# A change to a kernel

A Trainium2 kernel in Tile for eight cores. Each change is traced through the code before it is run; then its result is given, and at the end why.

## The inputs

From the reference program:

~~~python
kernel_name = 'mk_adaln_d1_jaxref_r4_d02860'
~~~

The reference program's inputs, by name, type and shape, before any split over the cores:

~~~text
L0_attn_x: bfloat16 [32, 512, 256]
L0_attn_ln1_w: bfloat16 [256]
L0_attn_ln1_b: bfloat16 [256]
L0_attn_ln2_w: bfloat16 [256]
L0_attn_ln2_b: bfloat16 [256]
L0_attn_q_w: bfloat16 [256, 256]
L0_attn_q_b: bfloat16 [256]
L0_attn_k_w: bfloat16 [256, 256]
L0_attn_k_b: bfloat16 [256]
L0_attn_v_w: bfloat16 [256, 256]
L0_attn_v_b: bfloat16 [256]
L0_attn_o_w: bfloat16 [256, 256]
L0_attn_o_b: bfloat16 [256]
L0_attn_in_proj_w: bfloat16 [256, 1024]
L0_attn_conv_w: bfloat16 [512, 4]
L0_attn_conv_b: bfloat16 [512]
L0_attn_x_proj_w: bfloat16 [512, 48]
L0_attn_dt_w: bfloat16 [16, 512]
L0_attn_dt_b: bfloat16 [512]
L0_attn_A_log: bfloat16 [512, 16]
L0_attn_D_param: bfloat16 [512]
L0_attn_ssm_out_w: bfloat16 [512, 256]
L0_attn_mix_weight: bfloat16 [256]
L0_attn_ffn_w1: bfloat16 [256, 1024]
L0_attn_ffn_b1: bfloat16 [1024]
L0_attn_ffn_w2: bfloat16 [1024, 256]
L0_attn_ffn_b2: bfloat16 [256]
L0_ffn_base_w: bfloat16 [256, 256]
L0_ffn_base_b: bfloat16 [256]
L0_ffn_lora_A: bfloat16 [8, 256, 16]
L0_ffn_lora_B: bfloat16 [8, 16, 256]
L0_ffn_router_w: bfloat16 [8, 256]
L0_ffn_router_b: bfloat16 [8]
L0_c: bfloat16 [32, 256]
L0_wmod: bfloat16 [256, 1536]
~~~

## The kernel

This version passes the check below. Parts that the changes do not touch are left out, as marked.

~~~python
# ... lines 1 to 3 stand in the diff
BF = mybir.dt.bfloat16
F32 = mybir.dt.float32
ALU = mybir.AluOpType
ACT = mybir.ActivationFunctionType
ET = mybir.EngineType
NB = 4
S = 512
# ... lines 11 to 16 stand in the diff
def kernel(tc, ins, outs):
    nc = tc.nc
    K = Kern(tc, ins, outs)
    K.run()
def bc3(ex):
# ... lines 22 to 30 stand in the diff
                tc.sbuf_pool(name="s", bufs=2) as self.s, \
                tc.tile_pool(name="dr", bufs=2, space=bass.MemoryType.DRAM) as self.dr, \
                tc.psum_pool(name="pg", bufs=2) as self.pg, \
# ... lines 34 to 66 stand in the diff
        lg = nc.gpsimd.dma_start
        la = nc.scalar.dma_start
# ... lines 69 to 75 stand in the diff
        self.voff = {}
        off = 0
        def vec(name, key, n):
# ... lines 79 to 81 left out
            v = I[key]
            if len(v.shape) == 1:
                src = v[:].rearrange("(k p) -> p k", p=128)
            else:
                src = v[:, :].rearrange("(k p) m -> p k m", p=128)
                sl = sl.rearrange("p (k m) -> p k m", m=v.shape[1])
            with nc.allow_non_contiguous_dma(reason="vectors"):
                (la if key == "L0_attn_A_log" else ld)(out=sl, in_=src)
# ... lines 90 to 96 stand in the diff
        ld(out=self.inw[:], in_=I["L0_attn_in_proj_w"][:, :].rearrange("(k p) n -> p k n", p=128))
        vec("convb", "L0_attn_conv_b", 4)
# ... lines 99 to 110 left out
        self.kw = wload("kw", "L0_attn_k_w", 2, D, ld)
# ... lines 112 to 123 left out
        self.rows = self.wt("rows", [128, 3, D])
# ... lines 125 to 133 left out
        ld(out=self.rbb[:], in_=I["L0_ffn_router_b"][:].partition_broadcast(128))
        self.moew = self.wt("moew", [128, 2, 384])
        with nc.allow_non_contiguous_dma(reason="lora"):
            for k in range(2):
                ld(out=self.moew[:, k, 256:384].rearrange("p (e r) -> p e r", r=16),
# ... lines 139 to 146 stand in the diff
        o, n = self.voff[name]
        return self.vf[:, o + i:o + i + 1]
    def setup_early(self):
        nc = self.nc
        self.ident = self.wt("ident", [128, 128])
        nc.gpsimd.memset(self.ident[:], 1.0)
        nc.gpsimd.affine_select(self.ident[:], self.ident[:], pattern=[[1, 128]], compare_op=ALU.is_equal,
                                fill=0.0, base=0, channel_multiplier=-1)
        self.mhalf = self.wt("mhalf", [128, 4], F32)
        nc.gpsimd.memset(self.mhalf[:], -0.5)
        self.setup_loads()
        cs = self.wt("cs", [4, D])
        self.act(cs[:], self.c_nat[:], ACT.Silu)
        ps = self.gen([128, 2, 4], BF)
        for k in range(2):
# ... lines 162 to 168 stand in the diff
            self.mod_bc(b, 0, [("sa", 0), ("ca", 1)])
    def mod_bc(self, b, col, names):
        nc = self.nc
        ps = self.gen([128, 512])
        for i, (nm, j) in enumerate(names):
            for k in range(2):
                nc.tensor.matmul(ps[:, i * D:(i + 1) * D], self.scB[:, k, b, :], self.wmod[:, k, j * D:(j + 1) * D],
# ... lines 176 to 182 left out
    def setup_vec(self):
# ... lines 184 to 198 left out
        idx = self.wt("idx", [128, 1], mybir.dt.int32)
# ... lines 200 to 213 left out
        for j in range(2):
            for p in range(2):
                nc.vector.tensor_scalar(self.qbm[:, j, p:p + 1], self.v("qb", j), mk[:, p:p + 1], None, op0=ALU.mult)
                nc.vector.tensor_scalar(self.kbm[:, j, p:p + 1], self.v("kb", j), mk[:, p:p + 1], aug[:, p:p + 1],
                                        op0=ALU.mult, op1=ALU.add)
        self.Dd = self.wt("Dd", [128, 4, 128])
        for i in range(4):
# ... lines 221 to 228 stand in the diff
        alb = self.wt("alb", [128, D])
        nc.vector.tensor_copy(alb[:], al[:])
        nc.vector.tensor_scalar(e[:], al[:], -1.0, 1.0, op0=ALU.mult, op1=ALU.add)
# ... lines 232 to 234 left out
        nc.gpsimd.tensor_tensor(self.owa[:], self.ow[:], bc(alb[:], [128, 2, D], 1), op=ALU.mult)
        self.sowa = self.wt("sowa", [128, 4, D])
        nc.gpsimd.tensor_tensor(self.sowa[:], self.sow[:], bc(omb[:], [128, 4, D], 1), op=ALU.mult)
        yield
        vbB = self.wt("vbB", [128, 2, 128])
        vo, _ = self.voff["vb"]
        nc.vector.tensor_copy(vbB[:], bc(self.vst[:, vo:vo + 2], [128, 2, 128], 2))
# ... lines 242 to 248 stand in the diff
        yield
        for k in range(2):
            ps = self.gen([128, 264], BF)
            for o in range(2):
                nc.tensor.transpose(ps[:, o * 128:(o + 1) * 128], self.bw_nat[:, o, k * 128:(k + 1) * 128], self.ident[:])
            nc.vector.tensor_copy(self.moew[:, k, 0:256], ps[:, 0:256])
        self.rwT = self.wt("rwT", [128, 2, 8])
        ps = self.gen([128, 2, 8], BF)
        for k in range(2):
            nc.tensor.transpose(ps[:, k, :], self.rw_nat[:, k * 128:(k + 1) * 128], self.ident[0:8, 0:8])
        nc.vector.tensor_copy(self.rwT[:], ps[:])
        yield
        for b in range(NB):
            self.mod_bc(b, 0, [("ga", 2), ("gb", 5)])
# ... lines 263 to 269 stand in the diff
            nc.vector.tensor_scalar(t[:], t[:], 0.25, None, op0=ALU.max)
            nc.vector.tensor_tensor(t[:], t[:], sg[:], op=ALU.mult)
            yield
        self.cbT = self.wt("cbT", [128, 2, NB], F32)
        self.sbT = self.wt("sbT", [128, 2, NB], F32)
        for dst, j, add in ((self.sbT, 3, 0.0), (self.cbT, 4, 1.0)):
            ps = self.gen([128, 2, NB])
# ... lines 277 to 282 left out
    def stats(self, srcs):
        nc = self.nc
        n = len(srcs)
        bs = self.st("bs", [128, 4, 6], F32)
        mv = self.st("mv", [128, 4, 2], F32)
# ... lines 288 to 291 left out
        ve = self.st("ve", [128, 4], F32)
        nc.vector.tensor_scalar(ve[:, 0:n], mv[:, 0:n, 1], EPS, None, op0=ALU.add)
        rs = self.st("rs", [128, 4], F32)
# ... lines 295 to 298 left out
    def to_channels(self, xn, scale, bias, name, pad=0):
# ... lines 300 to 303 left out
        ps = self.gen([128, 2, S], BF)
# ... lines 305 to 310 left out
    def phase_a(self, b):
        nc = self.nc
        xt = self.xt[b] if b in self.xt else self.load_x(b)
        mv, rs = self.stats([xt[:, t, :] for t in range(4)])
        xh = self.st("xh", [128, 4, D])
        for t in range(4):
            self.normalise(xh[:, t, :], xt[:, t, :], mv, rs, t)
        yield
        h = self.st("h", [128, 4, D], bufs=2)
        self.h[b] = h
        nc.vector.tensor_tensor(xh[:], xh[:], bc(self.mod["ca"][:, b, :], [128, 4, D], 1), op=ALU.mult)
        nc.vector.tensor_tensor(h[:], xh[:], bc(self.mod["sa"][:, b, :], [128, 4, D], 1), op=ALU.add)
        yield
        mv, rs = self.stats([h[:, t, :] for t in range(4)])
        xn = self.st("xh", [128, 4, D])
        for t in range(4):
            self.normalise(xn[:, t, :], h[:, t, :], mv, rs, t)
        yield
        if b == 0:
            self.setup_vec()
        xnT = self.to_channels(xn, [self.v("ln1w", 0), self.v("ln1w", 1)], [self.v("ln1b", 0), self.v("ln1b", 1)],
                               "xnT", pad=3)
        yield
        self.xnT[b] = xnT
# ... lines 335 to 348 left out
    def phase_a_silu(self, b):
        nc = self.nc
        xnT = self.xnT[b]
        xc = self.st("xc", [128, 4, S])
        for m in range(4):
            ps = self.gen([128, S])
            i = 0
            for j in range(4):
                for k in range(2):
                    nc.tensor.matmul(ps[:], self.cw[:, j, k, m * 128:(m + 1) * 128], xnT[:, k, j:j + S],
                                     start=(i == 0), stop=(i == 7))
                    i += 1
            self.gated(xc, m, ps, self.v("convb", m), self.hcb[:, m:m + 1])
            yield
        self.xc[b] = xc
    def phase_a_z(self, b):
        nc = self.nc
        xnT = self.xnT[b]
        zs = self.st("zs", [128, 4, S])
        for m in range(4):
            ps = self.gen([128, S])
            for k in range(2):
                nc.tensor.matmul(ps[:], self.inw[:, k, 512 + m * 128:512 + (m + 1) * 128], xnT[:, k, 3:3 + S],
                                 start=(k == 0), stop=(k == 1))
            self.gated(zs, m, ps, None, None)
            yield
        self.zs[b] = zs
    def phase_a_dbc(self, b):
        nc = self.nc
        xc = self.xc[b]
        ps = self.gen([48, S])
        for k in range(4):
            nc.tensor.matmul(ps[:], self.xpw[:, k, :], xc[:, k, :], start=(k == 0), stop=(k == 3))
# ... lines 382 to 388 stand in the diff
        pB = self.gen([128, 4, 16])
        for t in range(4):
            for k in range(4):
                nc.tensor.matmul(pB[:, t, :], xc[:, k, t * 128:(t + 1) * 128], self.xpw[:, k, 16:32],
                                 start=(k == 0), stop=(k == 3))
        bT = self.st("bT", [128, 4, 16])
        self.act(bT[:], pB[:], ACT.Copy)
        self.bT[b] = bT
        self.dg[b] = []
        yield
    def phase_a_dg(self, b):
        nc = self.nc
        bT = self.bT[b]
        for g in range(4):
            dg = self.st("dg", [128, 4, 4, 128], bufs=DGB)
            for t in range(4):
                nc.gpsimd.affine_select(dg[:, t], bc(bT[:, t, g * 4:g * 4 + 4], [128, 4, 128], 2),
                                        pattern=[[0, 4], [1, 128]], compare_op=ALU.is_equal, fill=0.0,
                                        base=0, channel_multiplier=-1)
            self.dg[b].append(dg)
            yield
    def phase_a_dt(self, b):
        nc = self.nc
        self.dt[b] = dt = self.st("dt", [128, 4, S])
        for m in range(4):
            ps = self.gen([128, S])
            nc.tensor.matmul(ps[:], self.dtw[:, m * 128:(m + 1) * 128], self.dbc[b][0:16, :], start=True, stop=True)
# ... lines 416 to 422 stand in the diff
            nc.vector.tensor_tensor(u[:], self.xc[b][:, sl, :], self.dt[b][:, sl, :], op=ALU.mult)
            ps = self.gen([128, 4, 2, 128], BF)
# ... lines 425 to 431 stand in the diff
        nc = self.nc
        xnT = self.xnT[b]
        q = self.st("q", [128, 2, 2, S], bufs=1)
        kk = self.st("k", [128, 2, 2, S], bufs=1)
        for dst, w, bias in ((q, self.qw, self.qbm), (kk, self.kw, self.kbm)):
            for j in range(2):
                ps = self.gen([128, S])
# ... lines 439 to 441 left out
                for p in range(2):
                    self.act(dst[:, j, p, :], ps[:], ACT.Identity, scale=self.mk[:, p:p + 1],
                                         bias=bias[:, j, p:p + 1])
# ... lines 445 to 447 left out
        for t2 in range(2):
# ... lines 449 to 456 left out
        self.qkv[b] = (q, kk, va)
        yield
    def attention(self, b):
        nc = self.nc
        q, kk, va = self.qkv[b]
        an = self.st("an", [128, 4, D], bufs=1)
        for j in range(2):
            for p in range(2):
                for half in range(2):
                    ex = self.st("ex", [128, 2, 1280])
                    offs = [0, 512, 1024, 896]
# ... lines 468 to 474 stand in the diff
                                r = 32 * (half * 2 + i)
                                nc.tensor.matmul(pss[i][:, o:o + S - kb * 128], kk[r:r + 32, j, p, kb * 128:(kb + 1) * 128],
                                                 q[r:r + 32, j, p, kb * 128:S], start=True, stop=True,
                                                 tile_position=(r, 0))
                        for i in range(2):
                            self.act(ex[:, i, o0:o0 + wd], pss[i][:, 0:wd], ACT.Exp, scale=0.25)
                        yield
                    for sl in (ex[:, :, 896:1024].unsqueeze(2), bc3(ex)):
# ... lines 483 to 501 left out
        at = self.st("at", [128, 2, S], bufs=1)
        ps = self.gen([128, 2, S], BF)
# ... lines 504 to 507 left out
        self.at[b] = at
        yield
    def load_bc(self, b, n4):
        t = self.st("bcast", [128, 4, S])
        self.nc.sync.dma_start(out=t[:].rearrange("p n s -> p (n s)"),
                               in_=self.dbcd[b][n4 * 4:n4 * 4 + 4, :].flatten().partition_broadcast(128))
        return t
# ... lines 515 to 521 stand in the diff
            m = dp * 2 + i
            nc.tensor.matmul(y[:, i, :], self.Dd[:, m, :], xc[:, m, :], start=True, stop=False)
        for n in range(16):
            if n % 4 == 0:
                ct = self.load_bc(b, n // 4)
            da = self.st("da", [128, 2, S], F32, bufs=3)
            hh = self.st("hh", [128, 2, S], bufs=3)
# ... lines 529 to 539 stand in the diff
                nc.tensor.matmul(y[:, i, :], self.ident[:], g[:, i, :], start=False, stop=(n == 15))
            yield
        nc.vector.tensor_tensor(self.yT[b][:, dp * 2:dp * 2 + 2, :], y[:], zs[:, dp * 2:dp * 2 + 2, :], op=ALU.mult)
        yield
    def phase_c(self, b):
        nc = self.nc
        at, yT, h = self.at[b], self.yT[b], self.h[b]
        x1 = self.st("x1", [128, 4, D], bufs=1)
        xn = self.st("xh", [128, 4, D])
        for t2 in range(2):
# ... lines 550 to 561 left out
            mv, rs = self.stats([ps[:, i, :] for i in range(2)])
# ... lines 563 to 568 left out
    def phase_c_gelu(self, b):
        nc = self.nc
        x1, h2T = self.c1[b]
        gT = self.st("gT", [128, 8, S], bufs=1)
        for m in range(8):
            ps = self.gen([128, S])
            for k in range(2):
                nc.tensor.matmul(ps[:], self.w1[:, k, m * 128:(m + 1) * 128], h2T[:, k, :], start=(k == 0), stop=(k == 1))
            self.act(gT[:, m, :], ps[:], ACT.Gelu, bias=self.v("b1", m))
        self.gT[b] = gT
    def phase_c2(self, b):
# ... lines 580 to 586 stand in the diff
            for i in range(2):
                t = t2 * 2 + i
                o = ps[:, i, :]
                nc.tensor.matmul(o, self.ident[:], x1[:, t, :], start=True, stop=False)
                nc.tensor.matmul(o, self.ident[:], self.rows[:, 1, :], start=False, stop=False)
                for k in range(8):
                    nc.tensor.matmul(o, gT[:, k, t * 128:(t + 1) * 128], self.w2[:, k, :], start=False, stop=(k == 7))
# ... lines 594 to 597 left out
        mv, rs = self.stats([x3[:, t, :] for t in range(4)])
# ... lines 599 to 602 left out
        h3T = self.to_channels(xn, [self.cbT[:, 0, b:b + 1], self.cbT[:, 1, b:b + 1]],
                               [self.sbT[:, 0, b:b + 1], self.sbT[:, 1, b:b + 1]], "h2T")
        yield
        ps = self.gen([128, 4, 8])
# ... lines 607 to 616 left out
        nc.vector.tensor_tensor(lg[:], lg[:], mx[:, :, 0:1].to_broadcast([128, 4, 8]), op=ALU.subtract)
        we = self.st("we", [128, 4, 8], F32)
        self.act(we[:], lg[:], ACT.Exp)
        nc.vector.tensor_tensor(we[:], we[:], ge[:], op=ALU.mult)
        sm = self.st("sm", [128, 4], F32)
        nc.vector.reduce_sum(sm[:], we[:], axis=mybir.AxisListType.X)
        nc.vector.reciprocal(sm[:], sm[:])
# ... lines 624 to 738 stand in the diff
~~~

## The check

Each version is built for the chip and then run in the instruction-level simulator with its race detector on. The run must end, and the outputs must be finite and agree with the reference within bounds. A version can fail by a data race, a semaphore race, a deadlock, NaN or inf, wrong values, a read of memory that it has not written, or a refusal by the build. The simulator fills memory that was never written with NaN and refuses most reads of bytes that still belong to an earlier tile. Tile gives a tile its slot at its first write; tiles of one tag take their slots in the order in which the code first writes them, while other ready work may be reordered; a deadlock over slots is found when the kernel is built. The race detector takes semaphore waits and drains, with what follows from them, as order. Queue order serves between TensorE's matmuls and transposes, except in the row-tile case below; on another engine it does not order a compute instruction's write after an earlier compute instruction's read, whatever the distance. It also counts as data races, when nothing orders them, two engines on one PSUM bank and 32-partition quadrant, reads included; two matmuls from different row tiles of one tiling mode into one bank and quadrant; and two Pool instructions in which different Q7 cores both read or both write the same 16 partitions, the cores being counted from each operand's start partition. A wait on an engine's compute instruction covers its earlier compute instructions. Most reads of SBUF or PSUM bytes last written under another tensor's name are refused, padding included.

## Change 1, to the kernel above

~~~diff
--- before.py
+++ after.py
@@ -1,3 +1,6 @@
+from contextlib import nullcontext
+import einops
+import numpy as np
 import concourse.tile as tile
 import concourse.bass as bass
 from concourse import mybir
@@ -11,6 +14,12 @@
 D = 256
 EPS = 1e-5
 DGB = 4
+LEAD = 2.5
+SLACK = {}
+TABLE = {ACT.Exp: "exp", ACT.Tanh: "exp", ACT.Silu: "silu", ACT.Softplus: "softplus", ACT.Gelu: "gelu"}
+HOP = {("DVE", "DVE"): 127, ("ACT", "ACT"): 60, ("POOL", "POOL"): 60, ("PE", "PE"): 0, ("SP", "SP"): 0}
+CROSS = {"PE": 200, "ACT": 150, "DVE": 100, "POOL": 100, "SP": 100}
+LOOSE = {"th", "xh", "bs", "mv", "ve", "rs"}
 def input_shard_spec():
     m = ("core_a", "core_b", "hbm")
     return {"L0_attn_x": (m, None, None), "L0_c": (m, None)}
@@ -22,9 +31,342 @@
     return ex[:, :, 0:1152].rearrange("p h (a q) -> p h a q", q=128)[:, :, 0:9:4, :]
 def bc(ap, shape, axis):
     return ap.unsqueeze(axis).to_broadcast(shape)
+class Buf:
+    def __init__(self, tag, shape, dt, make, space, bufs, ordered):
+        self.tag, self.shape, self.dt, self.make, self.space = tag, list(shape), dt, make, space
+        self.bufs, self.ordered = bufs, ordered
+        self.real = None
+        self.writes, self.reads, self.ops = [], [], []
+        self.bank = {}
+        self.alloc_op = None
+        self.left = 0
+class View:
+    def __init__(self, buf, arr, pr, ops):
+        self.buf, self.arr, self.pr, self.ops = buf, arr, pr, ops
+    @property
+    def esize(self):
+        return 4 if self.buf.dt == F32 else 2
+    @property
+    def shape(self):
+        return [self.pr[1] - self.pr[0]] + list(self.arr.shape[1:])
+    def _new(self, arr, op, pr=None):
+        return View(self.buf, arr, pr or self.pr, self.ops + (op,))
+    def __getitem__(self, idx):
+        idx = idx if isinstance(idx, tuple) else (idx,)
+        p = idx[0]
+        a, b, _ = p.indices(self.pr[1] - self.pr[0])
+        return self._new(self.arr[(slice(None),) + idx[1:]], ("__getitem__", (idx,), {}),
+                         (self.pr[0] + a, self.pr[0] + b))
+    def rearrange(self, pat, **kw):
+        return self._new(einops.rearrange(self.arr, pat, **kw), ("rearrange", (pat,), kw))
+    def unsqueeze(self, i):
+        return self._new(np.expand_dims(self.arr, i), ("unsqueeze", (i,), {}))
+    def to_broadcast(self, shape):
+        return self._new(np.broadcast_to(self.arr, [1] + list(shape[1:])), ("to_broadcast", (shape,), {}))
+    def region(self):
+        return (self.pr[0], self.pr[1], int(self.arr.min()), int(self.arr.max()))
+    def free(self):
+        return int(np.prod(self.arr.shape))
+    def resolve(self):
+        ap = self.buf.real
+        assert ap is not None, self.buf.tag
+        for name, args, kw in self.ops:
+            ap = getattr(ap, name)(*args, **kw)
+        return ap
+class DramView:
+    def __init__(self, buf, ops=()):
+        self.buf, self.ops = buf, ops
+    def __getitem__(self, idx):
+        return DramView(self.buf, self.ops + (("__getitem__", (idx,), {}),))
+    def flatten(self):
+        return DramView(self.buf, self.ops + (("flatten", (), {}),))
+    def partition_broadcast(self, n):
+        return DramView(self.buf, self.ops + (("partition_broadcast", (n,), {}),))
+    def region(self):
+        return (0, 1, 0, 1)
+    esize = 2
+    resolve = View.resolve
+def hits(a, b):
+    return a[0] < b[1] and b[0] < a[1] and a[2] <= b[3] and b[2] <= a[3]
+class Op:
+    def __init__(self, idx, eng, name, args, kw):
+        self.idx, self.eng, self.name, self.args, self.kw = idx, eng, name, args, kw
+        self.deps, self.succ, self.allocs, self.bufs = set(), [], [], []
+        self.cost, self.lat, self.table, self.group, self.prio, self.lead = 0, 0, None, None, 0.0, LEAD
+        self.start = self.end = None
+class Engine:
+    def __init__(self, rec, eng):
+        self.rec, self.eng = rec, eng
+    def __getattr__(self, name):
+        return lambda *a, **kw: self.rec.record(self.eng, name, list(a), kw)
+class Recorder:
+    def __init__(self, nc):
+        self.nc = nc
+        self.ops, self.rings = [], {}
+        self.group = None
+        self.lead = LEAD
+        self.last_scan = None
+        self.extra = []
+        for attr, eng in (("tensor", "PE"), ("scalar", "ACT"), ("vector", "DVE"), ("gpsimd", "POOL"), ("sync", "SP")):
+            setattr(self, attr, Engine(self, eng))
+    def buf(self, tag, shape, dt, make, space, bufs, ordered=True):
+        b = Buf(tag, shape, dt, make, space, bufs, ordered)
+        if space == "D":
+            return DramView(b)
+        n = int(np.prod(shape[1:]))
+        return View(b, np.arange(n).reshape([1] + list(shape[1:])), (0, shape[0]), ())
+    def record(self, eng, name, args, kw, writes=None, reads=None, cost=None, lat=0):
+        op = Op(len(self.ops), eng, name, args, kw)
+        op.lead = self.lead
+        self.ops.append(op)
+        views = [a for a in list(args) + list(kw.values()) if isinstance(a, (View, DramView))]
+        if writes is None:
+            out = kw.get("out", args[0] if args else None)
+            writes = [out] if isinstance(out, (View, DramView)) else []
+            reads = [v for v in views if v is not out]
+        self.touch(op, reads, writes)
+        if cost is None:
+            self.price(op, writes, reads)
+        else:
+            op.cost, op.lat = cost, lat
+        if self.group and op.table:
+            op.group = self.group
+        return op
+    def touch(self, op, reads, writes):
+        i = op.idx
+        for v in reads:
+            b, r = v.buf, v.region()
+            for j, q in b.writes:
+                if hits(r, q):
+                    op.deps.add(j)
+        for v in writes:
+            b, r = v.buf, v.region()
+            if b.alloc_op is None and b.make is not None:
+                b.alloc_op = i
+                op.allocs.append(b)
+                if b.ordered:
+                    ring = self.rings.setdefault(b.tag, [])
+                    if len(ring) >= b.bufs:
+                        op.deps.update(ring[len(ring) - b.bufs].ops)
+                    ring.append(b)
+            if b.alloc_op is not None:
+                op.deps.add(b.alloc_op)
+            for j, q in b.writes + b.reads:
+                if hits(r, q):
+                    op.deps.add(j)
+            if b.space == "P" and op.eng == "PE":
+                for bank in range(r[2] * v.esize // 2048, r[3] * v.esize // 2048 + 1):
+                    if bank in b.bank:
+                        op.deps.add(b.bank[bank])
+                    b.bank[bank] = i
+        for v in reads:
+            v.buf.reads.append((i, v.region()))
+        for v in writes:
+            v.buf.writes.append((i, v.region()))
+        for v in reads + writes:
+            if not v.buf.ops or v.buf.ops[-1] != i:
+                v.buf.ops.append(i)
+                op.bufs.append(v.buf)
+        op.deps.discard(i)
+    def price(self, op, writes, reads):
+        o = writes[0]
+        n = o.free() if isinstance(o, View) else 0
+        name = op.name
+        psum = any(v.buf.space == "P" for v in reads + writes)
+        wide = psum or any(v.buf.dt == F32 for v in reads + writes)
+        if name == "dma_start":
+            op.cost = 600
+            nbytes = (o.pr[1] - o.pr[0]) * n * 2 if isinstance(o, View) else 16384
+            op.lat = 2000 + nbytes / 180
+        elif op.eng == "DVE":
+            if name == "tensor_tensor_scan":
+                op.cost = 50 + 2.083 * n
+            elif name in ("tensor_tensor",):
+                op.cost = 62 + n * (1.04 if wide else 0.53)
+            elif name == "tensor_copy" or name == "memset":
+                op.cost = 62 + n * (1.04 if psum else 0.53 if wide else 0.27)
+            elif name == "tensor_scalar":
+                op.cost = 62 + n * (1.04 if psum else 0.53 if wide else 0.27) + 60 * (sum(isinstance(a, View) for a in op.args) - 2)
+            elif name == "reciprocal":
+                op.cost = 62 + 14 * n if n < 64 else 62 + 8 * n
+            elif name == "bn_stats":
+                op.cost = 65 + 1.04 * 256
+            else:
+                op.cost = 75 + n
+        elif op.eng == "ACT":
+            op.table = TABLE.get(op.args[2])
+            ptrs = isinstance(op.kw.get("scale"), View) + isinstance(op.kw.get("bias"), View)
+            op.cost = n * 0.833 + (51 if reads[0].buf.space == "P" else 93) + 93 * ptrs
+        elif op.eng == "POOL":
+            if op.kw.get("op") == ALU.pow:
+                op.cost = 80 + 165 * n
+            elif name == "tensor_tensor":
+                op.cost = 75 + 1.95 * n
+            elif name == "memset":
+                op.cost = 40 + 0.5 * n
+            else:
+                op.cost = 105 + 0.92 * n
+        elif op.eng == "PE":
+            op.cost = max(0.5 * n, 60) + 4
+    def chain(self, op):
+        if self.last_scan is not None:
+            self.extra.append((self.last_scan, op.idx))
+        self.last_scan = op.idx
+    @staticmethod
+    def allow_non_contiguous_dma(reason=""):
+        return nullcontext()
+    def custom(self, eng, fn, reads, writes, cost, lat):
+        self.record(eng, fn, [], {}, writes=writes, reads=reads, cost=cost, lat=lat)
+    def schedule(self):
+        ops = self.ops
+        for op in ops:
+            for b in list(op.allocs):
+                if b.space != "P" or b.tag == "y":
+                    continue
+                for j, _ in b.writes:
+                    if ops[j].eng == "PE":
+                        op.deps.update(d for d in ops[j].deps if d < op.idx)
+                for j, _ in b.reads:
+                    for nb in list(ops[j].allocs):
+                        if nb.space == "S" and not nb.ordered:
+                            ops[j].allocs.remove(nb)
+                            op.allocs.append(nb)
+                    op.deps.update(d for d in ops[j].deps if d < op.idx)
+        for op in ops:
+            for d in op.deps:
+                ops[d].succ.append(op.idx)
+        pseudo = {a: b for a, b in self.extra}
+        for op in reversed(ops):
+            t = max([ops[s].prio for s in op.succ], default=0.0)
+            if op.idx in pseudo:
+                t = max(t, ops[pseudo[op.idx]].prio)
+            op.prio = t + op.cost * op.lead + op.lat
+        waiting = [len(op.deps) for op in ops]
+        for op in ops:
+            for b in op.bufs:
+                b.left += 1
+        ready = {e: [] for e in ("PE", "ACT", "DVE", "POOL", "SP")}
+        avail = [0.0] * len(ops)
+        for op in ops:
+            if not waiting[op.idx]:
+                ready[op.eng].append(op)
+        free = {e: 0.0 for e in ready}
+        taken = {}
+        table, group, gleft = None, None, 0
+        gsize = {}
+        for op in ops:
+            if op.group:
+                gsize[op.group] = gsize.get(op.group, 0) + 1
+        order = []
+        done = 0
+        force = False
+        while done < len(ops):
+            best = None
+            for e, rl in ready.items():
+                cand, when = None, None
+                te = free[e]
+                opts = []
+                for op in rl:
+                    if e == "ACT" and group and op.table and op.group != group and not force:
+                        continue
+                    t = max(avail[op.idx], te)
+                    ok = True
+                    for b in op.allocs:
+                        ring = taken.setdefault(b.tag, [])
+                        need = sum(x.tag == b.tag for x in op.allocs)
+                        for k in range(need):
+                            q = len(ring) + k - b.bufs
+                            if q < 0:
+                                continue
+                            old = ring[q] if q < len(ring) else None
+                            if old is None or old.left:
+                                ok = False
+                                break
+                            t = max(t, old.last + 60)
+                        if not ok:
+                            break
+                    if ok:
+                        opts.append((t, op))
+                if not opts:
+                    continue
+                t0 = min(t for t, _ in opts)
+                t, op = max(((t, o) for t, o in opts if t <= t0 + SLACK.get(e, 0)), key=lambda x: (x[1].prio, -x[1].idx))
+                if best is None or t < best[0]:
+                    best = (t, op)
+            if best is None and not force:
+                force = True
+                self.forced = getattr(self, "forced", 0) + 1
+                continue
+            force = False
+            if best is None:
+                msg = []
+                for e, rl in ready.items():
+                    for op in rl[:12]:
+                        msg.append((e, op.idx, op.name, [b.tag for b in op.allocs], [b.tag for b in op.bufs], op.group))
+                for tag, ring in taken.items():
+                    for b in ring[-b.bufs:]:
+                        if b.left:
+                            o = [ops[i] for i in b.ops if ops[i].start is None]
+                            msg.append(("held", tag, [(x.idx, x.eng, x.name, len(x.deps), sum(ops[d].start is None for d in x.deps), [c.tag for c in x.allocs], [c.tag for c in x.bufs], [(d, ops[d].eng, ops[d].name, [c.tag for c in ops[d].bufs]) for d in x.deps if ops[d].start is None][:2]) for x in o][:4]))
+                for b in taken["gen"][-4:]:
+                    o = [ops[i] for i in b.ops if ops[i].start is None]
+                    msg.append(("GEN", [(x.idx, x.eng, x.name, x.allocs and x.allocs[0].tag, x.group, [c.tag for c in x.bufs], [(d, ops[d].eng, ops[d].name, [c.tag for c in ops[d].bufs]) for d in x.deps if ops[d].start is None][:2]) for x in o][:4]))
+                raise RuntimeError("no operation can run: %s of %s\n%s\n%s" % (done, len(ops), "\n".join(map(str, msg)), group))
+            t, op = best
+            e = op.eng
+            cost = op.cost
+            if e == "ACT" and op.table:
+                if op.table != table:
+                    cost += 1290
+                    table = op.table
+                if op.group:
+                    if group is None:
+                        group, gleft = op.group, gsize[op.group]
+                    if op.group == group:
+                        gleft -= 1
+                        if not gleft:
+                            group = None
+            op.start, op.end = t, t + cost + op.lat
+            free[e] = t + cost
+            ready[e].remove(op)
+            order.append(op)
+            done += 1
+            for b in op.allocs:
+                taken.setdefault(b.tag, []).append(b)
+            for b in op.bufs:
+                b.left -= 1
+                b.last = max(getattr(b, "last", 0), op.end)
+            for s in op.succ:
+                o = ops[s]
+                lat = HOP.get((e, o.eng), CROSS[e])
+                avail[s] = max(avail[s], op.end + lat)
+                waiting[s] -= 1
+                if not waiting[s]:
+                    ready[o.eng].append(o)
+        self.order = order
+        return max(o.end for o in ops)
+    def issue(self):
+        nc = self.nc
+        engines = {"PE": nc.tensor, "ACT": nc.scalar, "DVE": nc.vector, "POOL": nc.gpsimd, "SP": nc.sync}
+        def res(a):
+            return a.resolve() if isinstance(a, (View, DramView)) else a
+        for op in self.order:
+            for b in op.allocs:
+                b.real = b.make()
+            if callable(op.name):
+                op.name()
+                continue
+            args = [res(a) for a in op.args]
+            kw = {k: res(a) for k, a in op.kw.items()}
+            if op.name == "dma_start":
+                with nc.allow_non_contiguous_dma(reason="layout"):
+                    engines[op.eng].dma_start(*args, **kw)
+            else:
+                getattr(engines[op.eng], op.name)(*args, **kw)
 class Kern:
     def __init__(self, tc, ins, outs):
-        self.tc, self.nc, self.ins, self.out = tc, tc.nc, ins, outs[0]
+        self.tc, self.ins, self.out = tc, ins, outs[0]
+        self.nc = self.rec = Recorder(tc.nc)
     def run(self):
         tc = self.tc
         with tc.sbuf_pool(name="w", bufs=1) as self.w, \
@@ -34,33 +376,24 @@
                 tc.psum_pool(name="psc", bufs=2) as self.psc, \
                 tc.psum_pool(name="pb", bufs=2) as self.pb, \
                 tc.psum_pool(name="py", bufs=1) as self.py:
-            with tc.block(schedule_with_timeline_sim=True):
-                self.body()
+            self.body()
+            print("planned", self.rec.schedule(), getattr(self.rec, "forced", 0))
+            with tc.manual_schedule():
+                self.rec.issue()
     def act(self, *a, **kw):
-        return self.gate(self.nc.scalar.activation(*a, **kw))
-    def gate(self, i):
-        if self.in_group:
-            for p in self.act_prev:
-                self.order(i, p)
-            self.act_prev = []
-            if self.act_gate is not None:
-                self.order(i, self.act_gate)
-            self.act_gate = i
-        else:
-            if self.act_gate is not None:
-                self.order(i, self.act_gate)
-            self.act_prev.append(i)
-        return i
-    def order(self, later, earlier):
-        self.tc.add_manual_dep(later.ins, earlier.ins.name,
-                               mybir.DependencyInfo(mybir.DependencyClass.NoSync, mybir.DependencyReason.DATA),
-                               reason="activation table order")
+        return self.nc.scalar.activation(*a, **kw)
+    def psum(self, pool, tag, shape, dt, bufs, ordered):
+        return self.rec.buf(tag, shape, dt, lambda: pool.tile(shape, dt, name=tag, tag=tag), "P", bufs, ordered)
     def gen(self, shape, dt=F32):
-        return self.pg.tile(shape, dt, name="gen", tag="gen")
-    def st(self, name, shape, dt=BF, bufs=None):
-        return self.s.tile(shape, dt, name=name, tag=name, bufs=bufs) if bufs else self.s.tile(shape, dt, name=name, tag=name)
+        return self.psum(self.pg, "gen", shape, dt, 2, False)
+    def st(self, name, shape, dt=BF, bufs=2, tag=None):
+        tag = tag or name
+        return self.rec.buf(tag, shape, dt, lambda: self.s.tile(shape, dt, name=name, tag=tag, bufs=bufs), "S", bufs,
+                            tag not in LOOSE)
     def wt(self, name, shape, dt=BF):
-        return self.w.tile(shape, dt, name=name, tag=name)
+        v = self.rec.buf(name, shape, dt, None, "S", 1)
+        v.buf.real = self.w.tile(shape, dt, name=name, tag=name)
+        return v
     def setup_loads(self):
         nc, I = self.nc, self.ins
         ld = nc.sync.dma_start
@@ -69,7 +402,7 @@
         self.xt = {0: self.load_x(0)}
         self.c_nat = self.wt("c_nat", [4, D])
         la(out=self.c_nat[:], in_=I["L0_c"][:, :])
-        self.wmod = self.s.tile([128, 2, 6 * D], BF, name="wmod", tag="every", bufs=1)
+        self.wmod = self.st("wmod", [128, 2, 6 * D], BF, bufs=1, tag="every")
         la(out=self.wmod[:], in_=I["L0_wmod"][:, :].rearrange("(k p) n -> p k n", p=128))
         self.NV = 98
         self.vst = self.wt("vst", [128, self.NV])
@@ -90,7 +423,7 @@
             off += n
         vec("ln1w", "L0_attn_ln1_w", 2)
         vec("ln1b", "L0_attn_ln1_b", 2)
-        self.convb_w = self.s.tile([128, 512, 4], BF, name="convbw", tag="gT", bufs=1)
+        self.convb_w = self.st("convbw", [128, 512, 4], BF, bufs=1, tag="gT")
         la(out=self.convb_w[:].rearrange("p d j -> p (d j)"),
            in_=I["L0_attn_conv_w"][:, :].flatten().partition_broadcast(128))
         self.inw = self.wt("inw", [128, 2, 1024])
@@ -139,8 +472,8 @@
                    in_=I["L0_ffn_lora_A"][:, k * 128:(k + 1) * 128, :].rearrange("e p r -> p e r"))
         self.lbw = self.wt("lbw", [128, D])
         ld(out=self.lbw[:], in_=I["L0_ffn_lora_B"][:, :, :].rearrange("e r o -> (e r) o"))
-    def load_x(self, b):
-        t = self.st("xin", [128, 4, D])
+    def load_x(self, b, tag="xin"):
+        t = self.st(tag, [128, 4, D], bufs=1)
         self.nc.sync.dma_start(out=t[:], in_=self.ins["L0_attn_x"][b, :, :].rearrange("(t p) d -> p t d", p=128))
         return t
     def v(self, name, i=0):
@@ -162,7 +495,7 @@
             nc.tensor.transpose(ps[:, k, :], cs[:, k * 128:(k + 1) * 128], self.ident[0:4, 0:4])
         self.scT = self.wt("scT", [128, 2, 4])
         nc.vector.tensor_copy(self.scT[:], ps[:])
-        self.scB = self.s.tile([128, 2, 4, 128], BF, name="scB", tag="x3", bufs=1)
+        self.scB = self.st("scB", [128, 2, 4, 128], BF, bufs=1, tag="x3")
         nc.vector.tensor_copy(self.scB[:], bc(self.scT[:], [128, 2, 4, 128], 3))
         self.mod = {k: self.wt("mod_" + k, [128, NB, D]) for k in ("sa", "ca", "ga", "gb")}
         for b in range(NB):
@@ -221,8 +554,8 @@
             nc.gpsimd.tensor_scalar(self.Dd[:, i, :], self.ident[:], self.v("Dp", i), 0.0, op0=ALU.mult, op1=ALU.add)
     def setup_late(self):
         nc = self.nc
-        e = self.s.tile([128, D], F32, name="al_e", tag="x1", bufs=1)
-        al = self.s.tile([128, D], F32, name="al", tag="an", bufs=1)
+        e = self.st("al_e", [128, D], F32, bufs=1, tag="x1")
+        al = self.st("al", [128, D], F32, bufs=1, tag="an")
         self.act(e[:], self.mixb[:], ACT.Exp, scale=-1.0)
         nc.vector.tensor_scalar(al[:], e[:], 1.0, None, op0=ALU.add)
         nc.vector.reciprocal(al[:], al[:])
@@ -242,7 +575,7 @@
         ps = self.gen([128, D])
         for k in range(2):
             nc.tensor.matmul(ps[:], vbB[:, k, :], self.owa[:, k, :], start=(k == 0), stop=(k == 1))
-        ob = self.s.tile([128, D], F32, name="ob", tag="an", bufs=1)
+        ob = self.st("ob", [128, D], F32, bufs=1, tag="an")
         nc.vector.tensor_tensor(ob[:], self.rows[:, 0, :], alb[:], op=ALU.mult)
         self.obias = self.wt("obias", [128, D])
         nc.vector.tensor_tensor(self.obias[:], ps[:], ob[:], op=ALU.add)
@@ -263,7 +596,7 @@
             yield
         for nm in ("ga", "gb"):
             t = self.mod[nm]
-            sg = self.s.tile([128, NB, D], BF, name="sg", tag="sg", bufs=1)
+            sg = self.st("sg", [128, NB, D], BF, bufs=1, tag="sg")
             nc.vector.tensor_scalar(sg[:], t[:], 0.0, 2.0, op0=ALU.is_ge, op1=ALU.mult)
             nc.vector.tensor_scalar(sg[:], sg[:], -1.0, None, op0=ALU.add)
             nc.vector.tensor_tensor(t[:], t[:], sg[:], op=ALU.mult)
@@ -382,7 +715,7 @@
         dbc = self.st("dbc", [48, S])
         self.act(dbc[:], ps[:], ACT.Copy)
         self.dbc[b] = dbc
-        dram = self.dr.tile([16, S], BF, name="dbcd", tag="dbcd")
+        dram = self.rec.buf("dbcd", [16, S], BF, lambda: self.dr.tile([16, S], BF, name="dbcd", tag="dbcd"), "D", 2)
         nc.sync.dma_start(out=dram[:, :], in_=dbc[32:48, :])
         self.dbcd[b] = dram
         yield
@@ -416,7 +749,7 @@
             self.act(dt[:, m, :], ps[:], ACT.Softplus, bias=self.v("dtb", m))
     def phase_a_u(self, b):
         nc = self.nc
-        uT = self.st("uT", [128, 4, S])
+        uT = self.st("uT", [128, 2, 4, 256])
         for mp in range(2):
             u = self.st("th", [128, 2, S])
             sl = slice(2 * mp, 2 * mp + 2)
@@ -425,7 +758,7 @@
             for i in range(2):
                 for t in range(4):
                     nc.tensor.transpose(ps[:, t, i, :], u[:, i, t * 128:(t + 1) * 128], self.ident[:])
-            self.act(uT[:, :, mp * 256:(mp + 1) * 256], ps[:].rearrange("p t i s -> p t (i s)"), ACT.Copy)
+            self.act(uT[:, mp], ps[:].rearrange("p t i s -> p t (i s)"), ACT.Copy)
             yield
         self.uT[b] = uT
     def phase_a_qkv(self, b):
@@ -468,7 +801,7 @@
                     for kbs in ((0,), (1, 3), (2,)):
                         o0 = offs[kbs[0]]
                         wd = sum(S - kb * 128 for kb in kbs)
-                        pss = [self.psc.tile([128, S], F32, name="sc", tag="sc") for i in range(2)]
+                        pss = [self.psum(self.psc, "sc", [128, S], F32, 2, True) for i in range(2)]
                         for kb in kbs:
                             o = offs[kb] - o0
                             for i in range(2):
@@ -515,7 +848,7 @@
     def scan_unit(self, b, dp):
         nc = self.nc
         xc, zs, dt, uT = self.xc[b], self.zs[b], self.dt[b], self.uT[b]
-        y = self.py.tile([128, 2, S], F32, name="y", tag="y")
+        y = self.psum(self.py, "y", [128, 2, S], F32, 1, True)
         if dp == 0:
             self.yT[b] = self.st("yT", [128, 4, S], bufs=1)
         for i in range(2):
@@ -529,11 +862,12 @@
             for i in range(2):
                 m = dp * 2 + i
                 self.act(da[:, i, :], dt[:, m, :], ACT.Exp, scale=self.A[:, m, n:n + 1])
-                bp = self.pb.tile([128, S], F32, name="bp", tag="bp")
+                bp = self.psum(self.pb, "bp", [128, S], F32, 2, True)
                 for t in range(4):
-                    nc.tensor.matmul(bp[:, t * 128:(t + 1) * 128], uT[:, t, m * 128:(m + 1) * 128],
+                    nc.tensor.matmul(bp[:, t * 128:(t + 1) * 128], uT[:, m // 2, t, (m % 2) * 128:(m % 2 + 1) * 128],
                                      self.dg[b][n // 4][:, t, n % 4, :], start=True, stop=True)
-                nc.vector.tensor_tensor_scan(hh[:, i, :], da[:, i, :], bp[:], 0.0, op0=ALU.mult, op1=ALU.add)
+                sc = nc.vector.tensor_tensor_scan(hh[:, i, :], da[:, i, :], bp[:], 0.0, op0=ALU.mult, op1=ALU.add)
+                self.rec.chain(sc)
             g = self.st("g", [128, 2, S], bufs=3)
             nc.gpsimd.tensor_tensor(g[:], hh[:], bc(ct[:, n % 4, :], [128, 2, S], 1), op=ALU.mult)
             for i in range(2):
@@ -580,7 +914,7 @@
         nc = self.nc
         x1, h2T = self.c1[b]
         gT = self.gT[b]
-        xres = self.load_x(b)
+        xres = self.load_x(b, "xr")
         x3 = self.st("x3", [128, 4, D], bufs=1)
         for t2 in range(2):
             ps = self.gen([128, 2, D])
@@ -624,115 +958,84 @@
         nc.vector.tensor_scalar(sm[:], sm[:], 2.0, None, op0=ALU.mult)
         nc.vector.tensor_tensor(we[:], we[:], bc(sm[:], [128, 4, 8], 2), op=ALU.mult)
         yield
+        ps = self.gen([128, 4, 128])
         for t in range(4):
-            if t % 2 == 0:
-                ob = self.st("obuf", [128, 2, D])
-            ps = self.gen([128, 384])
             for k in range(2):
-                nc.tensor.matmul(ps[:], h3T[:, k, t * 128:(t + 1) * 128], self.moew[:, k, :], start=(k == 0), stop=(k == 1))
-            axw = self.st("axw", [128, 128])
-            nc.vector.tensor_tensor(axw[:].rearrange("p (e r) -> p e r", r=16),
-                                    ps[:, 256:384].rearrange("p (e r) -> p e r", r=16),
-                                    bc(we[:, t, :], [128, 8, 16], 2), op=ALU.mult)
-            pt = self.gen([128, 128], BF)
-            nc.tensor.transpose(pt[:], axw[:], self.ident[:])
-            axT = self.st("axT", [128, 128])
-            self.act(axT[:], pt[:], ACT.Copy)
-            o = ps[:, 0:256]
-            nc.tensor.matmul(o, axT[:], self.lbw[:], start=False, stop=False, skip_group_check=True)
-            nc.tensor.matmul(o, self.ident[:], self.rows[:, 2, :], start=False, stop=True, skip_group_check=True)
-            tmp = self.st("tmp", [128, D])
-            nc.vector.tensor_tensor(tmp[:], o, self.mod["gb"][:, b, :], op=ALU.mult)
-            nc.vector.tensor_tensor(ob[:, t % 2, :], tmp[:], x3[:, t, :], op=ALU.add)
-            if t % 2:
-                self.gather(b, ob, t // 2)
-            yield
+                nc.tensor.matmul(ps[:, t, :], h3T[:, k, t * 128:(t + 1) * 128], self.moew[:, k, 256:384],
+                                 start=(k == 0), stop=(k == 1))
+        axw = self.st("axw", [128, 4, 128], bufs=1)
+        nc.vector.tensor_tensor(axw[:].rearrange("p t (e r) -> p t e r", r=16),
+                                ps[:].rearrange("p t (e r) -> p t e r", r=16),
+                                bc(we[:], [128, 4, 8, 16], 3), op=ALU.mult)
+        pt = self.gen([128, 4, 128], BF)
+        for t in range(4):
+            nc.tensor.transpose(pt[:, t, :], axw[:, t, :], self.ident[:])
+        axT = self.st("axT", [128, 4, 128], bufs=1)
+        self.act(axT[:], pt[:], ACT.Copy)
+        for t2 in range(2):
+            ob = self.st("obuf", [128, 2, D])
+            ps = self.gen([128, 2, D])
+            for i in range(2):
+                t = t2 * 2 + i
+                for k in range(2):
+                    nc.tensor.matmul(ps[:, i, :], h3T[:, k, t * 128:(t + 1) * 128], self.moew[:, k, 0:256],
+                                     start=(k == 0), stop=False)
+                nc.tensor.matmul(ps[:, i, :], axT[:, t, :], self.lbw[:], start=False, stop=False)
+                nc.tensor.matmul(ps[:, i, :], self.ident[:], self.rows[:, 2, :], start=False, stop=True)
+            nc.vector.tensor_tensor(ob[:], ps[:], bc(self.mod["gb"][:, b, :], [128, 2, D], 1), op=ALU.mult)
+            nc.vector.tensor_tensor(ob[:], ob[:], x3[:, t2 * 2:t2 * 2 + 2, :], op=ALU.add)
+            self.gather(b, ob, t2)
     def gather(self, b, ob, t2):
-        tc, nc = self.tc, self.nc
+        tc, rec = self.tc, self.rec
+        real = tc.nc
         ev = self.st("every", [128, 8, 2 * D], bufs=1)
-        with tc.collective(replica_groups=[list(range(8))], shared_outs=[ev[:]], sems=1) as cc:
-            (recv,) = cc.sems
-            cc.remote_dma_broadcast_einops(ev[:], ob[:].rearrange("p t d -> p (t d)"), remote_sem=recv,
-                                           repeat="R p f -> S p R f")
-            cc.wait_inc(recv, 16, acquire=[ev[:]])
+        def send():
+            o, v = ob[:].resolve(), ev[:].resolve()
+            with tc.collective(replica_groups=[list(range(8))], shared_outs=[v], sems=1) as cc:
+                (recv,) = cc.sems
+                cc.remote_dma_broadcast_einops(v, o.rearrange("p t d -> p (t d)"), remote_sem=recv,
+                                               repeat="R p f -> S p R f")
+                cc.wait_inc(recv, 16, acquire=[v])
+        rec.custom("POOL", send, [ob[:]], [ev[:]], 1500, 6000)
         for r in range(8):
-            nc.sync.dma_start(out=self.out[r * NB + b, t2 * 256:(t2 + 1) * 256, :].rearrange("(t p) d -> p t d", p=128),
-                              in_=ev[:, r, :].rearrange("p (t d) -> p t d", d=D))
+            def store(r=r):
+                real.sync.dma_start(
+                    out=self.out[r * NB + b, t2 * 256:(t2 + 1) * 256, :].rearrange("(t p) d -> p t d", p=128),
+                    in_=ev[:, r, :].resolve().rearrange("p (t d) -> p t d", d=D))
+            rec.custom("SP", store, [ev[:, r, :]], [], 600, 3000)
     def body(self):
-        nc = self.nc
-        self.in_group, self.act_prev, self.act_gate = False, [], None
-        self.h, self.ssm, self.qkv, self.at, self.yT, self.dbcd = {}, {}, {}, {}, {}, {}
+        self.h, self.qkv, self.at, self.yT, self.dbcd = {}, {}, {}, {}, {}
         self.xnT, self.xc, self.zs, self.dt, self.uT, self.bT, self.dbc = ({} for _ in range(7))
         self.c1, self.gT, self.dg = {}, {}, {}
-        self.setup_early()
         def run(g):
             for _ in g:
                 pass
-        def group(name, *fs):
-            self.in_group = True
-            self.gate(nc.scalar.preload_act_table_set(name))
-            for f, b in fs:
-                f(b)
-            self.gate(nc.scalar.preload_act_table_set("exp_and_others"))
-            self.in_group = False
-            yield
-        run(self.phase_a(0))
-        run(self.phase_a_silu(0))
-        run(self.phase_a_dbc(0))
-        run(group("softplus", (self.phase_a_dt, 0)))
-        run(self.phase_a_u(0))
-        run(self.phase_a_dg(0))
-        run(self.phase_a_z(0))
-        def chain(*gs):
-            for g in gs:
-                yield from g
-        def weave(*gs):
-            gs = list(gs)
-            while gs:
-                for g in list(gs):
-                    if next(g, "end") == "end":
-                        gs.remove(g)
-                    else:
-                        yield
-        def take(g, n):
-            for _ in range(n):
-                if next(g, "end") == "end":
-                    return
-                yield
+        def group(name, f, b):
+            self.rec.group = (name, b)
+            f(b)
+            self.rec.group = None
+        def phase_a(b):
+            run(self.phase_a(b))
+            run(self.phase_a_silu(b))
+            run(self.phase_a_dbc(b))
+            group("softplus", self.phase_a_dt, b)
+            run(self.phase_a_u(b))
+            run(self.phase_a_dg(b))
+            run(self.phase_a_z(b))
+        self.setup_early()
+        phase_a(0)
+        run(self.phase_a_qkv(0))
+        run(self.setup_late())
         for b in range(NB):
-            more = b + 1 < NB
-            at = self.attention(b)
-            parts = []
-            if b == 0:
-                parts += [self.phase_a_qkv(0), self.setup_late()]
-            if b:
-                parts += [self.phase_c(b - 1), take(at, 4), group("gelu_and_others", (self.phase_c_gelu, b - 1))]
-            else:
-                parts += [take(at, 4)]
-            if more:
-                parts += [self.phase_a(b + 1), take(at, 3), self.phase_a_silu(b + 1), self.phase_a_dbc(b + 1),
-                          take(at, 4), group("softplus", (self.phase_a_dt, b + 1)),
-                          weave(chain(self.phase_a_u(b + 1), self.phase_a_dg(b + 1), self.phase_a_z(b + 1)),
-                                *([self.phase_c2(b - 1)] if b else []))]
-            elif b:
-                parts += [weave(self.phase_c2(b - 1), take(at, 12))]
-            parts += [at]
-            if more:
-                parts += [self.phase_a_qkv(b + 1)]
-            bg = chain(*parts)
-            nbg = 33 + (9 if b == 0 else 0) + (15 if b else 0) + (27 if more else 0)
-            done, total, acc = 0, 34, 0
             for dp in range(2):
-                for _ in self.scan_unit(b, dp):
-                    done += 1
-                    while acc * total < done * nbg:
-                        acc += 1
-                        if next(bg, "end") == "end":
-                            acc = 10 ** 9
-            n = 0
-            for _ in bg:
-                n += 1
-            print("batch", b, "left over", n)
-        run(self.phase_c(NB - 1))
-        run(group("gelu_and_others", (self.phase_c_gelu, NB - 1)))
-        run(self.phase_c2(NB - 1))
+                self.rec.lead = 1.0
+                run(self.scan_unit(b, dp))
+                self.rec.lead = LEAD
+            if b + 1 < NB:
+                phase_a(b + 1)
+            run(self.attention(b))
+            if b + 1 < NB:
+                run(self.phase_a_qkv(b + 1))
+            run(self.phase_c(b))
+            group("gelu", self.phase_c_gelu, b)
+            run(self.phase_c2(b))
~~~

### Trace

1. Hunks in order.
 - Imports, `LEAD`, `SLACK`, `TABLE`, `HOP`, `CROSS`, `LOOSE`: planner constants. `LOOSE` names tags th, xh, bs, mv, ve, rs.
 - `Buf`, `View`, `DramView`, `Op`, `Engine`, `Recorder`: record every instruction, plan an order under slot limits, then issue it.
 - `run`: `tc.manual_schedule()` replaces `tc.block(...)`; `act` loses its gating.
 - `gen`, `st`, `wt`, `psum`: symbolic buffers. Tags every, gT, x3, x1, an, sg keep bufs=1.
 - `load_x`: tag xin now bufs=1, new tag xr with bufs=1.
 - `dbcd`, `uT` (now [128,2,4,256]), `sc`, `y`, `bp`: recorded; scans chained for priority.
 - `phase_c2`: low-rank step batched over four t; axw and axT become [128,4,128] with bufs=1; tmp is removed.
 - `gather`: the collective and stores become custom operations.
 - `body`: straight recording order; weaving and preloads go.

2. uT indices. For mp=0, u holds m=0,1; `uT[:, mp]` receives `p t (i s)`, so m=1, t=2 sits at [0,2,128:256]. The reader takes `uT[:, m // 2, t, (m % 2) * 128:...]`, which for m=1 is the same range. m=3 gives mp=1, columns 128:256. Layout closed.

3. The new low-rank group. `ps = self.gen([128, 4, 128])` is 2048 bytes in F32, one bank. Are the four `start` groups interleaved by the planner? `if bank in b.bank: op.deps.add(b.bank[bank])` chains PE writes per bank, so t=0 finishes both k before t=1 clears the bits. The PSUM page says a first matmul clears bits and not data, so t=0 keeps its finished sums. `bc(we[:], [128, 4, 8, 16], 3)` matches `p t (e r)` with r=16. Only one DVE input lies in PSUM. `pt` in BF is 1 KiB.

4. The output group. For i=0: k=0 start, k=1, lbw, rows with stop; then i=1. The bank chain keeps that order. `ob` = ps·gb, then plus x3: the same arithmetic as the removed block, only rounded into ob rather than tmp. Banks: gen 2, sc 2, bp 2, y 2, eight in all.

5. Space. xin 2×2 KiB becomes xin 2 KiB plus xr 2 KiB. axw and axT go from 2×256 to 1024 bytes each, +512 each, and tmp releases 2×512. Net zero.

6. Does the recorder miss hazards? A read adds earlier overlapping writes, a write adds earlier writes and reads, with `arr.min()` to `arr.max()` conservative. Ordered tags add `ring[len(ring) - b.bufs].ops`. Real semaphores remain Tile's. `gather` resolves ob and ev when its custom operation is issued: ob has `real` from its first write, and ev is in that operation's `allocs`, made just before `op.name()`. wmod shares tag every with ev, and its last readers in `setup_late` are recorded earlier.

7. Table loads. The explicit preloads vanish. The Trainium skill says that the compiler back end normally places a load before each activation needing one, so no wrong table follows from the printed lines.

8. Ordered rings. Iteration b records scan(b), phase_a(b+1), attention(b), phase_c(b). h has bufs=2: h(2) is recorded in iteration 1, after phase_c(0), so its dependencies include phase_c(0)'s reads of h(0). h(3) likewise depends on phase_c(1). xc, dt, uT and dg(b+1) follow the recorded scan(b). All of these dependencies point backward.

9. The loose tag xh. It has two slots and no ring dependency: `if b.ordered:` skips it. Who can hold it? In phase_a the first xh is written by `self.normalise(xh[:, t, :], xt[:, t, :], mv, rs, t)` and freed only when h is written. For batch 2, h(2) waits for phase_c(0), yet the normalise needs only xin(2). So phase_a(2) can occupy one slot from early on until phase_c(0) has run.

10. Can batch 3 take the other slot? xin has one slot; xin(3) depends on xin(2)'s visible readers, bn_stats and normalise, and not on h(2). Once normalise(2) has run, the SP load of xin(3) is ready, and then stats(3) and normalise(3). They need a free xh slot, available once phase_a(1)'s second xh has been transposed into xnT(1). That first xh(3) then waits for h(3), hence for phase_c(1).

11. What does phase_c(0) need? `xn = self.st("xh", [128, 4, D])`, first written in its t2 loop, whose lines are left out; `phase_c` allocates xn there in any case. `force` relaxes only the activation groups, not slots.

12. Does timing avoid it? Each engine chooses among options with t ≤ t0 + 0, and priority breaks only ties at the earliest time. An idle DVE therefore runs any ready operation, however low its priority. phase_c(0) needs all of scan(0): 64 scans at 50 + 2.083·512 ≈ 1117 ns, about 71 µs, after the whole setup chain. xin(1), xin(2) and xin(3) each cost 600 plus about 3.5 µs, and their stats and normalise a few µs. Setup leaves DVE waiting on DMA, ACT and PE, so normalise(3) plausibly runs tens of µs before phase_c(0). A DVE or Pool kept busy with higher priorities throughout would keep the slot open; the costs of the left-out lines prevent an exact replay.

13. Other slots. gen gathers its readers' earlier dependencies into its allocation, so a held gen bank can drain. mv, ve and rs are acquired in one chain order, so at most two chains hold them and both advance until normalise needs xh. The xh cycle stands alone.

14. Weighing. Indices, banks, space and hazards close. The unguarded point is xh: two early phase_a batches can hold both slots while h waits for phase_c, which needs a slot itself. The planner has no lookahead against this, so the forecast is a deadlock found while the kernel is built. Its dependence on modelled times, part of them in left-out lines, leaves real room for a pass.

Verdict before the run: it deadlocks (chance of passing: 47 in 100).

### Result

The version passed the check.

## Why change 1 passed

A near version was refused by the build:

~~~text
ValueError: Not enough space for pool "s" with 158.90625 kb per partition, max_allocated=0 in MemoryType.SB. There was 158.375 kb per partition left
Pool allocated at kernel.py:436
~~~

From that version to this one:

~~~diff
--- before.py
+++ after.py
@@ -983,7 +983,6 @@
                 nc.tensor.matmul(ps[:, i, :], axT[:, t, :], self.lbw[:], start=False, stop=False)
                 nc.tensor.matmul(ps[:, i, :], self.ident[:], self.rows[:, 2, :], start=False, stop=True)
-            tmp = self.st("tmp", [128, 2, D], bufs=1)
-            nc.vector.tensor_tensor(tmp[:], ps[:], bc(self.mod["gb"][:, b, :], [128, 2, D], 1), op=ALU.mult)
-            nc.vector.tensor_tensor(ob[:], tmp[:], x3[:, t2 * 2:t2 * 2 + 2, :], op=ALU.add)
+            nc.vector.tensor_tensor(ob[:], ps[:], bc(self.mod["gb"][:, b, :], [128, 2, D], 1), op=ALU.mult)
+            nc.vector.tensor_tensor(ob[:], ob[:], x3[:, t2 * 2:t2 * 2 + 2, :], op=ALU.add)
             self.gather(b, ob, t2)
     def gather(self, b, ob, t2):
~~~

The tight point was space in pool "s". The near version needed 158.90625 KiB against 158.375 left, 544 bytes too many, and the build refused it.

It differs only by `tmp = self.st("tmp", [128, 2, D], bufs=1)`. At 2·256 BF elements that is 1024 bytes per partition. Here the product goes straight to `nc.vector.tensor_tensor(ob[:], ps[:], ...)` and x3 is added in place, so the pool falls to 157.90625 KiB by that arithmetic, 480 bytes under the limit.

The other printed growth balances. axw and axT go from 2·256 to 1024 bytes each, the old tmp released 2·512, and xin with xr still take 4 KiB. The deciding rule is that a tag takes its slots times its largest tile, and the sum must fit; limit and total come from the message.

The in-place add is ordered: each `ob[:]` is a fresh view, so `touch` records it as read and write and makes the add depend on the multiply.

The slot planner also finished; otherwise `raise RuntimeError("no operation can run` would have ended the build. Likely priority helped: scans are linked through `self.extra`, so a scan of batch 0 carries 128 scans, about 143 µs, more than its counterpart in batch 2.

On a chip. No chip run of this version is shown, and a pass in the simulator leaves that open.

The trace in hindsight. Step 12 turned a possible cycle into a forecast. It assumed that an idle DVE "plausibly" runs normalise(3) "tens of µs before phase_c(0)", without following the `prio` lines. `t = max(t, ops[pseudo[op.idx]].prio)` carries later scans back into earlier ones, and the reads of h(0) in phase_c(0) outrank h(2), which depends on them; a backlogged DVE therefore likely defers batches 2 and 3, although normalise(2) outranks h(2) as well and its left-out lines prevent an exact comparison. Idle gaps could still admit them, so the printed lines do not prove the cycle impossible; the run shows only that this plan avoided it. Steps 10 and 11 also spoke of any free slot, but `old = ring[q]` looks only at the tile taken two allocations earlier. A plan that closes the cycle was not run.

Step 14 ranked that possibility as the outcome although step 12 had conceded that the order was not replayed.

Step 5 was right: recounted, the net is zero. It did not weigh how little was spare, which only the near version's message reveals. Step 4 correctly noted that tmp was gone and step 5 counted its bytes, but neither saw that the build turned on them.

To carry over. When a change enlarges tiles in a pool that already builds, sum each tag's slots times its size before and after; here one 1 KiB temporary decided the build. A slot cycle over loose tags in a list scheduler like this planner is only a possibility until its modelled times and priorities have been followed to the allocations concerned.
